# A change to a kernel

A Trainium2 kernel in raw Bass. Each change is traced through the code before it is run; then its result is given, and at the end why.

## The inputs

From the reference program:

~~~python
kernel_name = 'mk_adaln_ffn_d2_seqx_r4_e2e80c'
~~~

The reference program's inputs, by name, type and shape:

~~~text
x: float32 [32, 64, 1024]
cond_512: float32 [32, 128]
L0_cond_weights: float32 [4, 64, 64, 3]
L0_cond_biases: float32 [4, 64]
L0_cond_mod_w: float32 [4, 64, 128]
L0_cond_mod_b: float32 [4, 64]
L0_ffn_A: float32 [64, 16, 1024]
L0_ffn_B: float32 [64, 1024, 16]
L0_ffn_Wr: float32 [64, 1024]
L1_cond_weights: float32 [4, 64, 64, 3]
L1_cond_biases: float32 [4, 64]
L1_cond_mod_w: float32 [4, 64, 128]
L1_cond_mod_b: float32 [4, 64]
L1_ffn_qweight: int32 [128, 1024]
L1_ffn_scales: float32 [1024, 1]
L1_ffn_zeros: float32 [1024, 1]
L1_ffn_bias: float32 [1024]
~~~

## The kernel

This version passes the check below. Parts that the changes do not touch are left out, as marked.

~~~python
from contextlib import ExitStack
import numpy as np
import concourse.bass as bass
import concourse.mybir as mybir
F32 = mybir.dt.float32
F32R = mybir.dt.float32r
I32 = mybir.dt.int32
ALU = mybir.AluOpType
ACT = mybir.ActivationFunctionType
AX = mybir.AxisListType
class Buffers:
    pass
B, C, D = 32, 64, 1024
STYLE = 128
P = 128
NPAIR = B // 2
H = D // 2
DOWN_PAIRS, R_PAIRS, E_PAIRS = 3, 4, 4
NE, RANK = 64, 16
KR = NE * RANK
GROUPS = ((0, 384), (384, 768), (768, NE + KR))
KT = D // P
TAPS = 3
LAYERS = 4
SCALE = 1.0 / float(np.sqrt(C * TAPS ** 2))
# ... lines 26 to 31 left out
def program(nc, t):
    with ExitStack() as outer:
        def sem(name):
            return outer.enter_context(nc.semaphore(name))
        def tensor(stack, name, shape, dt):
            return stack.enter_context(nc.sbuf_tensor(name, shape, dt))
        conv_ps = [outer.enter_context(nc.psum_tensor(f"conv_ps{i}", [P, 512], F32)) for i in range(2)]
        fold_ps = [outer.enter_context(nc.psum_tensor(f"fold_ps{i}", [P, 512], F32)) for i in range(2)]
        prod_ps = [outer.enter_context(nc.psum_tensor(f"prod_ps{i}", [P, 512], F32)) for i in range(2)]
        turn_ps = [outer.enter_context(nc.psum_tensor(f"turn_ps{i}", [P, 512], F32)) for i in range(2)]
        ident = tensor(outer, "ident", [P, P], F32)
# ... lines 43 to 46 left out
        fold2_hi, fold2_lo = tensor(outer, "fold2_hi", [P, 6 * C], F32R), tensor(outer, "fold2_lo", [P, 6 * C], F32R)
        down_T = tensor(outer, "down_T", [P, DOWN_PAIRS, C], F32)
        style_tab = tensor(outer, "style_tab", [P, LAYERS, B], F32)
# ... lines 50 to 54 left out
        S = Buffers()
        S.link = sem("link")
        S.edges_clear = sem("edges_clear")
        S.edges_loaded = sem("edges_loaded")
        S.edges_copied = sem("edges_copied")
        S.ident_ready = sem("ident_ready")
        S.eps_ready = sem("eps_ready")
        S.pool_link = sem("pool_link")
        S.style_loaded, S.taps_loaded, S.cols_loaded = sem("style_loaded"), sem("taps_loaded"), sem("cols_loaded")
        S.w1_loaded, S.f3_loaded, S.w2_loaded = sem("w1_loaded"), sem("f3_loaded"), sem("w2_loaded")
        S.down_loaded, S.up_loaded, S.turn_loaded = sem("down_loaded"), sem("up_loaded"), sem("turn_loaded")
        S.down_blurred, S.up_blurred, S.turn_blurred = sem("down_blurred"), sem("up_blurred"), sem("turn_blurred")
        S.hi = {g: sem(f"hi_{g}") for g in ("w1", "f3", "f2", "turn", "w2", "down")}
        S.lo = {g: sem(f"lo_{g}") for g in ("w1", "f3", "f2", "turn", "w2", "down")}
        S.down_ready = sem("down_ready")
        S.scale3_ready = sem("scale3_ready")
        S.a_hi_ready, S.a_lo_ready = sem("a_hi_ready"), sem("a_lo_ready")
        S.style_done = sem("style_done")
# ... lines 73 to 78 stand in the diff
        S.inner_ready = sem("inner_ready")
        S.root_ready = sem("root_ready")
        S.bias4_ready = sem("bias4_ready")
        S.edge_ready = sem("edge_ready")
        S.edge_done = sem("edge_done")
        S.edges_done = sem("edges_done")
        S.fold3_done = sem("fold3_done")
        S.fold_in_hi = sem("fold_in_hi")
        S.fold_in_ready = sem("fold_in_ready")
        S.fold3_ready = sem("fold3_ready")
        S.fold2_done = sem("fold2_done")
        S.fold3_hi = sem("fold3_hi")
        S.fold2_ready = sem("fold2_ready")
        S.fold2_lo = sem("fold2_lo")
        S.sums_reduced = sem("sums_reduced")
        S.cond_done = sem("cond_done")
        S.cond_out = sem("cond_out")
        S.fold2_hi = sem("fold2_hi")
        S.xin_loaded0 = sem("xin_loaded0")
        S.xin_loaded1 = sem("xin_loaded1")
        S.layer1_done = sem("layer1_done")
        S.xin_hi = sem("xin_hi")
        S.xin_split = sem("xin_split")
        S.cond_ready = sem("cond_ready")
        S.layer1_scaled = sem("layer1_scaled")
        S.layer1_hi = sem("layer1_hi")
        S.layer1_ready = sem("layer1_ready")
        S.turned = sem("turned")
        S.xt_hi = sem("xt_hi")
        S.xt_ready = sem("xt_ready")
        S.x1_ready = sem("x1_ready")
        S.hidden_done = sem("hidden_done")
        S.gated = sem("gated")
        S.gated_turned = sem("gated_turned")
        S.hgt_ready = sem("hgt_ready")
        S.out_done = sem("out_done")
        S.top_max = sem("top_max")
        S.exp_ready = sem("exp_ready")
        S.hgt_hi = sem("hgt_hi")
        S.tail = sem("tail")
        S.res_loaded = sem("res_loaded")
        S.slot_loaded = [sem(f"slot_loaded{k}") for k in range(SLOTS)]
        S.rowsum_done = sem("rowsum_done")
        S.rowsum_read = sem("rowsum_read")
        S.biased = sem("biased")
        S.y_ready = sem("y_ready")
        S.x1_stored = sem("x1_stored")
        S.quant_loaded = sem("quant_loaded")
        S.consts_loaded = sem("consts_loaded")
        S.ident_clear = sem("ident_clear")
        S.spread_ready = sem("spread_ready")
        S.y_stored = sem("y_stored")
        S.last_stored = sem("last_stored")
        S.quant_ready = sem("quant_ready")
        S.nibble_ready = sem("nibble_ready")
        S.b_hi_ready = sem("b_hi_ready")
        S.b_lo_ready = sem("b_lo_ready")
        S.a_loaded = [sem(f"a_loaded{k}") for k in range(KT)]
        S.b_loaded = [sem(f"b_loaded{k}") for k in range(KT)]
        x_pairs, out_pairs = t["x"], t["out"]
        def low(out, whole, hi):
            return nc.vector.tensor_tensor(out, whole, hi.bitcast(F32), ALU.subtract)
        link_count = [0]
        def link(v, ins):
            link_count[0] += 1
            ins.then_inc(S.link, 1)
            v.wait_ge(S.link, link_count[0])
# ... lines 146 to 156 left out
        def setup_inputs(stack, L, s):
            T = lambda n, s: tensor(stack, f"L{L}_{n}", s, F32)
# ... lines 159 to 164 left out
        def setup_kept(stack, L, s):
            T = lambda n, s: tensor(stack, f"L{L}_{n}", s, F32)
# ... lines 167 to 170 left out
        def setup_down(stack, L, s):
            T = lambda n, s: tensor(stack, f"L{L}_{n}", s, F32)
            s.down_three = T("down_three", [P, 4, C])
            s.down_raw, s.down_sum = T("down_raw", [P, 4, C]), T("down_sum", [P, 2, C])
        def setup_up(stack, L, s):
            T = lambda n, s: tensor(stack, f"L{L}_{n}", s, F32)
            s.up_sum, s.up = T("up_sum", [P, 2, C]), T("up", [P, 6, C])
            s.style_sq = T("style_sq", [P, LAYERS, B])
# ... lines 179 to 184 stand in the diff
            s.w2_raw, s.turn = T("w2_raw", [P, 2 * P]), T("turn", [P, 8, C])
            s.w2_hi, s.w2_lo = T("w2_hi", [P, 2, P], F32R), T("w2_lo", [P, 2, P], F32R)
            s.turn_hi, s.turn_lo = T("turn_hi", [P, 4, P], F32R), T("turn_lo", [P, 4, P], F32R)
            s.down_hi, s.down_lo = T("down_hi", [P, 5 * C], F32R), T("down_lo", [P, 5 * C], F32R)
            s.x_edge = T("x_edge", [P, 2, B, 4])
            s.edge, s.edge_hi, s.edge_lo = [None] * 4, [None] * 4, [None] * 4
            for i in range(2):
                n = 4 - i
                s.edge[i], s.edge_hi[i], s.edge_lo[i] = T(f"side{i}", [P, 2, n, B]), T(f"side_hi{i}", [P, 2, n, B], F32R), T(f"side_lo{i}", [P, 2, n, B], F32R)
                s.edge[i + 2], s.edge_hi[i + 2], s.edge_lo[i + 2] = s.edge[i], s.edge_hi[i], s.edge_lo[i]
            s.scaled = T("side_scaled", [P, 2, 3, B])
        mod_b = lambda s, l: s.cols[:, l:l + 1]
        bias_of = lambda s, l: s.cols[:, LAYERS + l:LAYERS + l + 1]
        def first_loads(sp, L, s):
# ... lines 199 to 208 stand in the diff
        def edge_loads(sp, s, samples):
            src = x_scratch.rearrange("p (two c) (f j) -> c (p two) f j", two=2, f=2)[:, samples, :, :]
            with nc.allow_non_contiguous_dma(reason="a few words of each row"):
# ... lines 212 to 216 left out
        def edge_copies(v, s, bufs):
            v.wait_ge(S.x1_ready, 2 * NPAIR + 1)
# ... lines 219 to 234 left out
        def squares_tensor(pe, L, s):
# ... lines 236 to 239 left out
            last.then_inc(S.squares_done, 1)
        def inner_tensor(pe, L, s, step):
            pe.wait_ge(S.inner_ready, 2 * L + step + 1)
            nc.tensor.matmul(inner_ps[L][:, step * B:(step + 1) * B], s.wsum_T[:, LAYERS + step].rearrange("i two o -> i (two o)"),
                             (s.bias2, s.inner)[step][0:C, :], start=True, stop=True).then_inc(S.inner_done, 1)
        TURN_TILES = ((4, 7), (0, 3), (6, 5), (2, 1))
        flat2 = lambda w: w[:, :, :].rearrange("p q m -> p (q m)")
# ... lines 247 to 253 left out
        def tile_hi(L, s, group):
            hi, _, raw = tile_group(s, group)
            scale = SCALE if group in ("w1", "f3", "w2") else 1.0
            nc.scalar.activation(hi, raw, ACT.Identity, scale=scale).then_inc(S.hi[group], 1)
        def raw_lo(v, L, s, group):
            hi, lo, raw = tile_group(s, group)
            v.wait_ge(S.hi[group], L + 1)
            nc.vector.scalar_tensor_tensor(out=lo, in0=raw, scalar=SCALE, in1=hi.bitcast(F32), op0=ALU.mult, op1=ALU.subtract).then_inc(S.lo[group], 1)
        def blurred_lo(pool, L, s, group):
            hi, lo, blurred = tile_group(s, group)
            pool.wait_ge(S.hi[group], L + 1)
            nc.gpsimd.tensor_tensor(lo, blurred, hi.bitcast(F32), ALU.subtract).then_inc(S.lo[group], 1)
        def act_down(act, L, s):
            act.wait_ge(S.down_blurred, L + 1)
            nc.scalar.activation(down_T[:, :, :], s.down[:, 1:4, :], ACT.Identity).then_inc(S.down_ready, 1)
        def act_root(act, L, s):
            act.wait_ge(S.squares_done, L + 1)
            if L == 0:
# ... lines 272 to 277 stand in the diff
            ins.then_inc(S.pool_link, 1)
            pool.wait_ge(S.pool_link, pool_links[0])
        def fold_pads(pool, s):
            G = nc.gpsimd
            G.memset(s.down[:, 0:5:4, :], 0.0)
            pool_link(pool, G.memset(s.up[:, 0:6:5, :], 0.0))
        def turn_pads(pool, s):
            G = nc.gpsimd
            G.memset(s.turn_raw[:, 0:3, :], 0.0)
            pool_link(pool, G.memset(s.turn_raw[:, 8:11, :], 0.0))
        def blur_down(pool, L, s):
            G = nc.gpsimd
            pool.wait_ge(S.down_loaded, 16 * (L + 1))
            pool_link(pool, G.tensor_scalar(s.down_three[:, :, :], s.down_raw[:, :, :], 3 * SCALE / 8, None, ALU.mult))
            pool_link(pool, G.tensor_scalar(s.down_raw[:, :, :], s.down_raw[:, :, :], SCALE / 8, None, ALU.mult))
            G.tensor_tensor(s.down[:, 1:4:2, :], s.down_three[:, 0:4:3, :], s.down_raw[:, 1:3, :], ALU.add)
            pool_link(pool, G.tensor_tensor(s.down_sum[:, :, :], s.down_three[:, 1:3, :], s.down_raw[:, 0:4:3, :], ALU.add))
            G.tensor_tensor(s.down[:, 2, :], s.down_sum[:, 0, :], s.down_sum[:, 1, :], ALU.add).then_inc(S.down_blurred, 1)
        def blur_up(pool, L, s):
            G = nc.gpsimd
            pool.wait_ge(S.up_loaded, 16 * (L + 1))
            pool_link(pool, G.tensor_scalar(s.up[:, 1:5, :], s.up[:, 1:5, :], SCALE / 4, None, ALU.mult))
            G.tensor_tensor(s.up_sum[:, 0, :], s.up[:, 3, :], s.up[:, 1, :], ALU.add)
            pool_link(pool, G.tensor_tensor(s.up_sum[:, 1, :], s.up[:, 2, :], s.up[:, 4, :], ALU.add))
            pool_link(pool, G.tensor_scalar(s.up_sum[:, :, :], s.up_sum[:, :, :], 3.0, None, ALU.mult))
            G.tensor_tensor(s.up[:, 2:4, :], s.up_sum[:, :, :], s.up[:, 2:4, :], ALU.add).then_inc(S.up_blurred, 1)
        def blur_turn(pool, L, s):
            G = nc.gpsimd
            pool.wait_ge(S.turn_loaded, 16 * (L + 1))
# ... lines 307 to 310 left out
            pool_link(pool, G.tensor_scalar(s.turn_in[:, :, :], s.turn_in[:, :, :], 3.0, None, ALU.mult))
            for tile, (first, second) in enumerate(TURN_TILES):
                two = slice(first, second + 1, second - first) if second > first else slice(first, second - 1 if second else None, second - first)
                last = G.tensor_tensor(s.turn[:, 2 * tile:2 * tile + 2, :], s.turn_in[:, two, :], s.turn_out[:, two, :], ALU.add)
            last.then_inc(S.turn_blurred, 1)
        def sums_vector(v, L, s):
            V = nc.vector
            v.wait_ge(S.taps_loaded, 16 * (L + 1))
# ... lines 319 to 329 stand in the diff
            v.wait_ge(S.cols_loaded, 16 * (L + 1))
            for l in range(LAYERS):
                last = V.tensor_scalar(style_tab[:, l, :], tables_ps[L][:, 64 + l * B:64 + (l + 1) * B], mod_b(s, l), None, ALU.add)
            link(v, last)
            v.sem_inc(S.style_tab_ready, 1)
            V.tensor_tensor(s.style_sq[:, :, :], style_tab[:, :, :], style_tab[:, :, :], ALU.mult).then_inc(S.style_sq_ready, 1)
# ... lines 336 to 344 stand in the diff
            link(v, V.tensor_scalar(s.newton[:, :], s.newton[:, :], -0.5, 1.5, ALU.mult, ALU.add))
            link(v, V.tensor_tensor(demod, demod, s.newton[:, :], ALU.mult))
            st, de = (lambda l: style_tab[:, l, :]), (lambda l: demod_tab[:, l, :])
            bi = lambda l: bias_of(s, l)
            V.tensor_tensor(scale3[:, :], de(2), st(3), ALU.mult).then_inc(S.scale3_ready, 1)
# ... lines 350 to 355 stand in the diff
        def inner_vector(v, L, s, step):
            V = nc.vector
            v.wait_ge(S.inner_done, 2 * L + step + 1)
            if step == 0:
                link(v, V.tensor_tensor(s.inner[:, :], inner_ps[L][:, 0:B], scale3[:, :], ALU.mult))
                V.scalar_tensor_tensor(out=s.inner[:, :], in0=s.inner[:, :], scalar=SCALE, in1=s.bias3[:, :], op0=ALU.mult, op1=ALU.add).then_inc(S.inner_ready, 1)
            else:
                link(v, V.scalar_tensor_tensor(out=bias4[:, :], in0=inner_ps[L][:, B:2 * B], scalar=SCALE, in1=demod_tab[:, 3, :], op0=ALU.mult, op1=ALU.mult))
                V.tensor_scalar(bias4[:, :], bias4[:, :], bias_of(s, 3), None, ALU.add).then_inc(S.bias4_ready, 1)
        def edge_tensor(pe, L, s, layer):
# ... lines 366 to 369 left out
            pe.wait_ge(S.lo[("w1", "turn", "w2", "down")[layer]], L + 1)
# ... lines 371 to 382 left out
        def edge_vector(v, L, s, step):
# ... lines 384 to 441 left out
        def conv_buffers(b):
            T = lambda n, s, d=F32R: tensor(outer, n, s, d)
# ... lines 444 to 458 left out
        def act_fold_start(act, c, bufs, first=False):
# ... lines 460 to 467 left out
        def dve_fold_start(v, c, bufs):
            for a in range(2):
                v.wait_ge(S.fold_in_hi, 2 * c + a + 1)
                nc.vector.scalar_tensor_tensor(out=bufs.v_lo[:, :, a, :], in0=down_T[:, :, :], scalar=at(scale3, c, a, bufs),
                                               in1=bufs.v_hi[:, :, a, :].bitcast(F32), op0=ALU.mult, op1=ALU.subtract).then_inc(S.fold_in_ready, 1)
        def pe_fold3(pe, c, bufs, first=False):
# ... lines 474 to 479 left out
            hi, lo = flat(bufs.v_hi), flat(bufs.v_lo)
# ... lines 481 to 487 left out
        def act_fold3(act, c, bufs, first=False):
# ... lines 489 to 496 left out
        def dve_fold3(v, c, bufs):
            v.wait_ge(S.fold3_hi, 2 * c + 2)
            for a in range(2):
                nc.vector.scalar_tensor_tensor(out=bufs.r_lo[:, :, a, :], in0=fold3_out(a), scalar=at(scale2, c, a, bufs),
                                               in1=bufs.r_hi[:, :, a, :].bitcast(F32), op0=ALU.mult, op1=ALU.subtract).then_inc(S.fold3_ready, 1)
        FOLD2 = [(0, 0, 0), (2, 0, 1), (4, 0, 2), (1, 1, 1), (3, 1, 2)]
        def pe_fold2(pe, c, bufs, first=False):
# ... lines 504 to 515 left out
        def act_fold2(act, c, bufs, first=False):
# ... lines 517 to 520 left out
            blocks = fold_ps[1][:, :].rearrange("p (q o) -> p q o", o=C)
            hi = bufs.e_hi
# ... lines 523 to 526 left out
        def dve_fold2(v, c, bufs):
            flat = lambda ap: ap.rearrange("p q a m -> p (q a) m")
            blocks = fold_ps[1][:, :].rearrange("p (q o) -> p q o", o=C)
            v.wait_ge(S.fold2_hi, 2 * c + 1)
            lo = bufs.e_lo
# ... lines 532 to 535 left out
        def act_split(act, c, a, bufs, first=False):
# ... lines 537 to 543 left out
        def dve_split(v, c, a, bufs, first=False):
# ... lines 545 to 552 left out
        def pe_layer1(pe, c, a, bufs, first=False):
            pe.wait_ge(S.xin_split, 2 * c + a + 1)
            if first:
                pe.wait_ge(S.lo["w1"], bufs.first_sample // B + 1)
            if not first or bufs.first_sample:
                pe.wait_ge(S.cond_out, 2 * c + a - 1)
            cut = lambda w: (lambda i: w[a][:, i:i + H])
            products(conv_ps[a][:, :], (0, 1), tiles(w1_hi), tiles(w1_lo), cut(bufs.x_hi), cut(bufs.x_lo)).then_inc(S.layer1_done, 1)
        def act_layer1(act, c, a, bufs):
            act.wait_ge(S.layer1_done, 2 * c + a + 1)
            act.nop(nofuse=True)
            ps, hi = conv_ps[a], bufs.h_hi[a]
            nc.scalar.activation(ps[:, :], ps[:, :], ACT.Identity, bias=at(bias1, c, a, bufs), scale=at(scale1, c, a, bufs)).then_inc(S.layer1_scaled, 1)
            act.wait_ge(S.layer1_scaled, 2 * c + a + 1)
            nc.scalar.activation(hi[0:C, 1:H + 1], ps[0:C, :], ACT.Identity)
            nc.scalar.activation(hi[C:P, 2:H + 2], ps[C:P, :], ACT.Identity).then_inc(S.layer1_hi, 1)
        def dve_layer1(v, c, a, bufs):
            v.wait_ge(S.layer1_hi, 2 * c + a + 1)
            low(bufs.h_lo[a][0:C, 1:H + 1], conv_ps[a][0:C, :], bufs.h_hi[a][0:C, 1:H + 1])
            low(bufs.h_lo[a][C:P, 2:H + 2], conv_ps[a][C:P, :], bufs.h_hi[a][C:P, 2:H + 2]).then_inc(S.layer1_ready, 1)
        def pe_cond(pe, c, a, bufs):
            if a == 0:
                pe.wait_ge(S.fold2_hi, 2 * c + 2)
                pe.wait_ge(S.fold2_ready, c + 1)
            pe.wait_ge(S.layer1_ready, 2 * c + a + 1)
            cut = lambda w: (lambda q: w[a][:, q:q + H])
            products(conv_ps[a][:, :], (3, 2, 1, 0), tiles(bufs.e_hi[:, :, a, :]), tiles(bufs.e_lo[:, :, a, :]), cut(bufs.h_hi), cut(bufs.h_lo)).then_inc(S.cond_done, 1)
        def act_cond(act, c, a, bufs):
            act.wait_ge(S.cond_done, 2 * c + a + 1)
            act.nop(nofuse=True)
            nc.scalar.activation(bufs.cond[:, a, 1:H - 1], conv_ps[a][:, 1:H - 1], ACT.Identity, bias=at(bias4, c, a, bufs),
                                 scale=at(demod_tab[:, LAYERS - 1, :], c, a, bufs)).then_inc(S.cond_out, 1)
        def act_ends(act, c, a, bufs):
            n = 2 * c + a - bufs.first_sample
            ends = cond_edge[:, :, n:n + 1] if isinstance(n, int) else cond_edge[:, :, bass.ds(n, 1)]
            nc.scalar.activation(bufs.cond[:, a, 0:H:H - 1], ends.rearrange("p s u -> p (s u)"), ACT.Identity).then_inc(S.cond_ready, 1)
# ... lines 589 to 597 left out
        def pe_turn(pe, f, bufs, packed):
            for a in range(2):
                pe.wait_ge(S.cond_ready, 2 * f + a + 1)
                for j in range(4):
                    cols = slice(j, H, 4) if packed else slice(j * P, (j + 1) * P)
                    last = nc.tensor.transpose(turn_ps[a][:, j * P:(j + 1) * P], bufs.cond[:, a, cols], ident[:, :])
                last.then_inc(S.turned, 1)
        def act_turn(act, f, bufs):
            for a in range(2):
                act.wait_ge(S.turned, 2 * f + a + 1)
                nc.scalar.activation(bufs.xt_hi[:, :, a * C:(a + 1) * C], turn_ps[a][:, :].rearrange("p (k o) -> p k o", k=KT),
                                     ACT.Identity).then_inc(S.xt_hi, 1)
        def dve_turn(v, f, bufs):
            for a in range(2):
                v.wait_ge(S.xt_hi, 2 * f + a + 1)
# ... lines 613 to 627 stand in the diff
            last.then_inc(S.hidden_done, 1)
        def pe_gated_turn(pe, f, bufs):
            for n in range(2):
                pe.wait_ge(S.gated, 3 * f + n + 2)
                for j in range(4):
                    last = nc.tensor.transpose(turn_ps[n][:, j * P:(j + 1) * P], bufs.gated[:, n * 512 + j * P:n * 512 + (j + 1) * P], ident[:, :])
                last.then_inc(S.gated_turned, 1)
        def pe_adapter_out(pe, f, bufs, n, first=False):
            pe.wait_ge(S.hgt_ready, 2 * f + 2)
            cols = slice(n * 512, (n + 1) * 512)
# ... lines 638 to 644 left out
        def act_exp(act, f, bufs):
            act.wait_ge(S.top_max, f + 1)
            nc.scalar.activation(bufs.gate_exp[:, :], bufs.scores[:, :], ACT.Exp, bias=bufs.neg_max[:, 0:1]).then_inc(S.exp_ready, 1)
        def act_gated_turn(act, f, bufs):
            for n in range(2):
                act.wait_ge(S.gated_turned, 2 * f + n + 1)
                nc.scalar.activation(bufs.xt_hi[:, 4 * n:4 * n + 4, :], turn_ps[n][:, :].rearrange("p (k o) -> p k o", k=4),
                                     ACT.Identity).then_inc(S.hgt_hi, 1)
# ... lines 653 to 674 left out
        def dve_gate(v, f, n, bufs):
            v.wait_ge(S.hidden_done, 3 * f + n + 1)
            by_rank = lambda ap: ap.rearrange("p (r k) -> p r k", k=NE)
            first, end = max(GROUPS[n][0], NE), GROUPS[n][1]
# ... lines 679 to 686 left out
        def dve_first_residual(v, f, bufs):
            v.wait_ge(S.res_loaded, 16 * (f + 1))
            for n in range(2):
                cols = slice(n * 512, (n + 1) * 512)
# ... lines 691 to 702 left out
        def pe_quant(pe, f, n, bufs, apart=False):
# ... lines 704 to 707 left out
            cols = slice(n * 512, (n + 1) * 512)
# ... lines 709 to 715 left out
        def dve_second_residual(v, f, bufs, last=False):
# ... lines 717 to 732 left out
        set0, set1 = Buffers(), Buffers()
        conv = Buffers()
        conv_buffers(conv)
        level0 = ExitStack()
        buf0 = level_buffers(conv, 0)
        T0 = lambda n, s, d=F32: tensor(level0, n, s, d)
        buf0.a_hi = T0("a_hi", [P, KT, NE + KR], F32R)
        with ExitStack() as stage:
            a_raw = tensor(stage, "a_raw", [P, KT, NE + KR], F32)
        buf0.a_lo = T0("a_lo", [P, KT, NE + KR], F32R)
        buf0.scores, buf0.rest, buf0.rest2 = T0("scores", [P, NE]), T0("rest", [P, NE]), T0("rest2", [P, NE])
        buf0.chosen = buf0.rest
        buf0.gate_exp, buf0.gate, buf0.top = T0("gate_exp", [P, NE]), T0("gate", [P, NE]), T0("top", [P, 2 * 8])
        buf0.neg_max, buf0.norm = T0("neg_max", [P, 1]), T0("norm", [P, 3])
        buf0.cond = T0("cond0", [P, 2, H])
# ... lines 748 to 751 left out
        buf0.b_hi = T0("b_hi", [P, KT, D], F32R)
# ... lines 753 to 759 left out
        buf0.b_lo = T0("b_lo", [P, KT, D], F32R)
        buf0.xt, buf0.res = T0("xt0", [P, KT, 2, P], F32R), T0("res0", [P, D])
        buf0.xt_hi, buf0.xt_lo = buf0.xt[:, :, 0, :], buf0.xt[:, :, 1, :]
        setup_inputs(level0, 1, set1)
        setup_kept(level0, 1, set1)
        buf0.gated = buf0.cond[:, :, :].rearrange("p a h -> p (a h)")
# ... lines 766 to 790 left out
        def act_a(act, first, end):
            act_chunks(act, first, end, S.a_loaded, a_raw, buf0.a_hi, S.a_hi_ready)
        def act_b(act, first, end):
            act_chunks(act, first, end, S.b_loaded, b_raw, buf0.b_hi, S.b_hi_ready)
        def dve_a(v, first, end):
            for k in range(first, end):
                v.wait_ge(S.a_hi_ready, k + 1)
                low(buf0.a_lo[:, k, :], a_raw[:, k, :], buf0.a_hi[:, k, :]).then_inc(S.a_lo_ready, 1)
        def dve_b(v, first, end):
            for k in range(first, end):
                v.wait_ge(S.b_hi_ready, k + 1)
                low(buf0.b_lo[:, k, :], b_raw[:, k, :], buf0.b_hi[:, k, :]).then_inc(S.b_lo_ready, 1)
# ... lines 803 to 807 left out
        def act_nibbles(act, first, end):
            for k in range(first, end):
                act.wait_ge(S.nibble_ready, k + 1)
                nc.scalar.activation(quant[:, k, :], nibble[k % 2][:, :], ACT.Identity).then_inc(S.quant_ready, 1)
# ... lines 812 to 818 left out
        block = outer.enter_context(nc.Block())
        @block.sync
# ... lines 821 to 828 stand in the diff
                sp.dma_start(a_raw[:, k, :], t["adapter_in"][:, k, :]).then_inc(S.a_loaded[k], 16)
            sp.wait_ge(S.xin_split, 2)
# ... lines 831 to 833 left out
            sp.wait_ge(S.down_ready, 1)
            for group in ("w1", "f3", "f2", "turn", "w2", "down"):
                sp.wait_ge(S.lo[group], 1)
# ... lines 837 to 839 left out
            sp.dma_start(set1.f3_raw[:, :], t["L1_f3"]).then_inc(S.f3_loaded, 16)
            sp.dma_start(set1.cols[:, :], t["L1_cols"]).then_inc(S.cols_loaded, 16)
# ... lines 842 to 848 left out
            sp.dma_start(set1.down_raw[:, :, :], t["L1_down"]).then_inc(S.down_loaded, 16)
            sp.dma_start(set1.up[:, 1:5, :], t["L1_up"]).then_inc(S.up_loaded, 16)
            sp.wait_ge(S.xin_split, 2 * NPAIR + 2)
            sp_load(sp, NPAIR + 1, False)
            sp.wait_ge(S.hidden_done, 3 * NPAIR)
            sp.dma_start(set1.turn_raw[:, 3:8, :], t["L1_turn"]).then_inc(S.turn_loaded, 16)
            sp.dma_start(packed[:, :], t["L1_ffn_qweight"]).then_inc(S.quant_loaded, 16)
            sp.dma_start(set1.w2_raw[:, :], t["L1_w2"]).then_inc(S.w2_loaded, 16)
# ... lines 857 to 870 left out
                sp.dma_start(out_pairs[NPAIR - 1][:, n * 512:(n + 1) * 512], buf1[(END - 1) % SLOTS].res[:, n * 512:(n + 1) * 512]).then_inc(S.last_stored, 16)
            sp.wait_ge(S.last_stored, 32)
# ... lines 873 to 895 stand in the diff
                pool.dma_start(x_scratch[i], buf0.res[:, :]).then_inc(S.x1_stored, 16)
                pool.wait_ge(S.x1_stored, 16 * i + 16)
# ... lines 898 to 901 left out
            fold_pads(pool, set1)
# ... lines 903 to 906 left out
            pool.wait_ge(S.hidden_done, 3 * NPAIR)
# ... lines 908 to 912 left out
            pool.wait_ge(S.x1_ready, 2 * NPAIR + 1)
# ... lines 914 to 918 left out
            def add_bias(slot, loads):
                b = buf1[slot]
                pool.wait_ge(S.slot_loaded[slot], 16 * loads)
                nc.gpsimd.tensor_tensor(b.res[:, :], b.res[:, :], b.bias[:, :], ALU.add).then_inc(S.biased, 1)
# ... lines 923 to 928 left out
            pool.wait_ge(S.edges_done, 2)
# ... lines 930 to 943 left out
                    load_residual(f + SLOTS, f % SLOTS)
            pool.wait_ge(S.y_stored, 16 * (NPAIR - 1))
# ... lines 946 to 975 stand in the diff
                pe_gated_turn(pe, i, buf0)
# ... lines 977 to 984 stand in the diff
            first_pair(0, True)
            with pe.Fori(1, NPAIR - 2) as i:
# ... lines 987 to 1004 left out
            pe.wait_ge(S.bias4_ready, 2)
# ... lines 1006 to 1077 left out
        def _(act):
            def edge_tiles(L, s):
                act.wait_ge(S.turn_blurred, L + 1)
                tile_hi(L, s, "turn")
                act.wait_ge(S.w2_loaded, 16 * (L + 1))
                tile_hi(L, s, "w2")
                tile_hi(L, s, "down")
            def ready(L):
                act.wait_ge(S.bias4_ready, L + 1)
                act.wait_ge(S.edges_done, L + 1)
            def split(c, bufs, first=False):
                for a in range(2):
                    act_split(act, c, a, bufs, first)
# ... lines 1091 to 1139 stand in the diff
                    act_cond(act, c, a, buf0)
                    act_ends(act, c, a, buf0)
                split(c + 1, buf0)
# ... lines 1143 to 1149 left out
            tile_hi(1, set1, "w1")
            act.wait_ge(S.f3_loaded, 32)
            tile_hi(1, set1, "f3")
            act_gated_turn(act, f, buf0)
            for a in range(2):
                act_cond(act, c, a, buf0)
                act_ends(act, c, a, buf0)
            split(NPAIR, buf1[NPAIR % SLOTS], True)
            act_root(act, 1, set1)
            act_down(act, 1, set1)
            act.wait_ge(S.up_blurred, 2)
            tile_hi(1, set1, "f2")
            nc.scalar.preload_act_table(ACT.Exp)
            slot = lambda f: buf1[f % SLOTS]
            f, c = NPAIR - 1, NPAIR
            act_fold_start(act, c, slot(c), True)
            act.wait_ge(S.tables_ready, 2)
            first_step(f, False, slot(c))
            act_fold_start(act, c + 1, slot(c + 1))
            act_gated_turn(act, f, buf0)
            act.wait_ge(S.bias4_ready, 2)
# ... lines 1171 to 1237 left out
        def _(v):
            v.sem_inc(S.x1_ready, 1)
# ... lines 1240 to 1244 left out
            def split(c, bufs, first=False):
                for a in range(2):
                    dve_split(v, c, a, bufs, first)
            dve_pads(v, conv)
            sums_vector(v, 0, set0)
# ... lines 1250 to 1295 stand in the diff
            first_pair(0, True)
            with v.Fori(1, NPAIR - 2) as i:
# ... lines 1298 to 1300 left out
            dve_fold_start(v, c, buf0)
# ... lines 1302 to 1405 left out
def level_arrays(cond, w, biases, mod_w, mod_b):
# ... lines 1407 to 1409 left out
    cols = np.concatenate([twice(mod_b).T, twice(biases).T], axis=1)
# ... lines 1411 to 1430 left out
    for L in range(2):
# ... lines 1432 to 1455 left out
~~~

## The check

Each version is built for the chip and then run in the instruction-level simulator with its race detector on. The run must end, and the outputs must be finite and agree with the reference within bounds. A version can fail by a data race, a semaphore race, a deadlock, NaN or inf, wrong values, a read of memory that it has not written, or a refusal by the build. The simulator fills memory that was never written with NaN and refuses most reads of bytes that still belong to an earlier tile. The race detector takes semaphore waits and drains, with what follows from them, as order. Queue order serves between TensorE's matmuls and transposes, except in the row-tile case below; on another engine it does not order a compute instruction's write after an earlier compute instruction's read, whatever the distance. It also counts as data races, when nothing orders them, two engines on one PSUM bank and 32-partition quadrant, reads included; two matmuls from different row tiles of one tiling mode into one bank and quadrant; and two Pool instructions in which different Q7 cores both read or both write the same 16 partitions, the cores being counted from each operand's start partition. A wait on an engine's compute instruction covers its earlier compute instructions. Most reads of SBUF or PSUM bytes last written under another tensor's name are refused, padding included.

## Change 1, to the kernel above

~~~diff
--- before.py
+++ after.py
@@ -73,6 +73,9 @@
         S.style_sq_ready = sem("style_sq_ready")
         S.style_tab_ready = sem("style_tab_ready")
         S.pads_ready = sem("pads_ready")
+        S.tiles_cleared = sem("tiles_cleared")
+        S.three_ready = sem("three_ready")
+        S.head_blurred = {g: sem(f"head_blurred_{g}") for g in ("down", "f2", "turn")}
         S.squares_done = sem("squares_done")
         S.tables_ready = sem("tables_ready")
         S.inner_done = sem("inner_done")
@@ -179,6 +182,8 @@
             s.var, s.root, s.newton = T("var", [P, LAYERS * B]), T("root", [P, LAYERS * B]), T("newton", [P, LAYERS * B])
         def setup_turn(stack, L, s):
             T = lambda n, s: tensor(stack, f"L{L}_{n}", s, F32)
+            if not L:
+                s.three = T("three", [P, P])
             s.turn_raw, s.turn_out, s.turn_in = T("turn_raw", [P, 11, C]), T("turn_out", [P, 8, C]), T("turn_in", [P, 8, C])
         def setup_edges(stack, L, s):
             T = lambda n, s, d=F32: tensor(stack, f"L{L}_{n}", s, d)
@@ -199,10 +204,6 @@
             sp.dma_start(s.head[:, :], t[f"L{L}_head"]).then_inc(S.style_loaded, 16)
             sp.dma_start(s.taps[:, :, :, :], t[f"L{L}_taps"]).then_inc(S.taps_loaded, 16)
             sp.dma_start(s.w1_raw[:, :], t[f"L{L}_w1"]).then_inc(S.w1_loaded, 16)
-        def fold_loads(sp, L, s):
-            sp.dma_start(s.down_raw[:, :, :], t[f"L{L}_down"]).then_inc(S.down_loaded, 16)
-            sp.dma_start(s.f3_raw[:, :], t[f"L{L}_f3"]).then_inc(S.f3_loaded, 16)
-            sp.dma_start(s.up[:, 1:5, :], t[f"L{L}_up"]).then_inc(S.up_loaded, 16)
         def edge_weight_loads(sp, L, s):
             sp.dma_start(s.turn_raw[:, 3:8, :], t[f"L{L}_turn"]).then_inc(S.turn_loaded, 16)
             sp.dma_start(s.w2_raw[:, :], t[f"L{L}_w2"]).then_inc(S.w2_loaded, 16)
@@ -272,6 +273,58 @@
                 act.wait_ge(S.eps_ready, 1)
             nc.scalar.activation(s.root[:, :], tables_ps[L][:, 256:256 + LAYERS * B], ACT.Sqrt, bias=eps_col[:, 0:1],
                                  scale=SCALE * SCALE).then_inc(S.root_ready, 1)
+        head_ps = {"down": fold_ps[1], "f2": prod_ps[1], "turn": prod_ps[0]}
+        def head_blur(pe, s, group):
+            if group == "down":
+                pe.wait_ge(S.down_loaded, 16)
+                pe.wait_ge(S.ident_ready, 1)
+                pe.wait_ge(S.three_ready, 1)
+                steps = [(s.three, s.down_raw[:, 0:2, :], 0), (s.three, s.down_raw[:, 2:4, :], 1), (ident, s.down_raw[:, 1:2, :], 0),
+                         (ident, s.down_raw[:, 0:1, :], 1), (ident, s.down_raw[:, 3:4, :], 1), (ident, s.down_raw[:, 2:3, :], 2)]
+            elif group == "f2":
+                pe.wait_ge(S.up_loaded, 16)
+                steps = [(ident, s.up[:, 1:5, :], 0), (s.three, s.up[:, 1:3, :], 1), (s.three, s.up[:, 3:5, :], 1)]
+            else:
+                pe.wait_ge(S.turn_loaded, 16)
+                raw = s.turn_raw[:, 3:8, :]
+                steps = [(ident, raw, 0), (s.three, raw, 1), (s.three, raw, 2), (ident, raw, 3)]
+            for i, (w, blocks, first) in enumerate(steps):
+                n = blocks.shape[1]
+                last = nc.tensor.matmul(head_ps[group][:, first * C:(first + n) * C], w[:, :], blocks.rearrange("p q c -> p (q c)"),
+                                        start=(i == 0), stop=(i == len(steps) - 1), skip_group_check=True)
+            last.then_inc(S.head_blurred[group], 1)
+        def head_tile(s, group):
+            return {"f2": (fold2_hi[:, C:5 * C], fold2_lo[:, C:5 * C], head_ps["f2"][:, 0:4 * C], SCALE / 4),
+                    "turn": (flat2(s.turn_hi), flat2(s.turn_lo), flat2(s.turn), 1.0),
+                    "down": (s.down_hi[:, C:4 * C], s.down_lo[:, C:4 * C], flat2(down_T), 1.0)}[group]
+        def head_hi(act, s, group):
+            hi, _, whole, scale = head_tile(s, group)
+            if group == "down":
+                act.wait_ge(S.down_ready, 1)
+            elif group == "turn":
+                act.wait_ge(S.turn_blurred, 1)
+            else:
+                act.wait_ge(S.head_blurred[group], 1)
+            nc.scalar.activation(hi, whole, ACT.Identity, scale=scale).then_inc(S.hi[group], 1)
+        def head_turn(act, s):
+            act.wait_ge(S.head_blurred["turn"], 1)
+            blocks = head_ps["turn"][:, :].rearrange("p (h j c) -> p h j c", h=2, j=4)
+            for n, two in enumerate((slice(0, 4, 3), slice(2, 0, -1))):
+                last = nc.scalar.activation(s.turn[:, 4 * n:4 * n + 4, :].rearrange("p (h j) c -> p h j c", h=2), blocks[:, ::-1, two, :],
+                                            ACT.Identity, scale=SCALE / 4)
+            last.then_inc(S.turn_blurred, 1)
+        def head_lo(v, s, group):
+            v.wait_ge(S.hi[group], 1)
+            v.wait_ge(S.tiles_cleared, 1)
+            hi, lo, whole, scale = head_tile(s, group)
+            if scale == 1.0:
+                last = low(lo, whole, hi)
+            else:
+                last = nc.vector.scalar_tensor_tensor(out=lo, in0=whole, scalar=scale, in1=hi.bitcast(F32), op0=ALU.mult, op1=ALU.subtract)
+            last.then_inc(S.lo[group], 1)
+        def head_down(act, s):
+            act.wait_ge(S.head_blurred["down"], 1)
+            nc.scalar.activation(flat2(down_T), head_ps["down"][:, 0:DOWN_PAIRS * C], ACT.Identity, scale=SCALE / 8).then_inc(S.down_ready, 1)
         pool_links = [0]
         def pool_link(pool, ins):
             pool_links[0] += 1
@@ -319,11 +372,13 @@
             if L:
                 link(v, V.tensor_reduce(s.wsum_T[:, LAYERS:, 0, :], s.taps[:, 2:4, :, :], AX.X, ALU.add))
             link(v, V.tensor_tensor(s.squares[:, :, :, :], s.taps[:, :, :, :], s.taps[:, :, :, :], ALU.mult))
-            last = V.tensor_reduce(s.wsum_T[:, 0:LAYERS, 0, :], s.squares[:, :, :, :], AX.X, ALU.add)
-            if not L:
-                last = V.tensor_reduce(s.wsum_T[:, LAYERS:, 0, :], s.taps[:, 2:4, :, :], AX.X, ALU.add)
-            link(v, last)
-            V.tensor_copy(s.wsum_T[:, :, 1, :], s.wsum_T[:, :, 0, :])
+            link(v, V.tensor_reduce(s.wsum_T[:, 0:LAYERS, 0, :], s.squares[:, :, :, :], AX.X, ALU.add))
+            end = LAYERS + 2 if L else LAYERS
+            V.tensor_copy(s.wsum_T[:, 0:end, 1, :], s.wsum_T[:, 0:end, 0, :])
+        def tap_sums_vector(v, s):
+            V = nc.vector
+            link(v, V.tensor_reduce(s.wsum_T[:, LAYERS:, 0, :], s.taps[:, 2:4, :, :], AX.X, ALU.add))
+            V.tensor_copy(s.wsum_T[:, LAYERS:, 1, :], s.wsum_T[:, LAYERS:, 0, :])
         def style_vector(v, L, s):
             V = nc.vector
             v.wait_ge(S.style_done, L + 1)
@@ -336,9 +391,15 @@
         def tables_vector(v, L, s):
             n = L + 1
             V = nc.vector
-            v.wait_ge(S.root_ready, n)
             demod = demod_tab[:, :, :].rearrange("o l b -> o (l b)")
+            if not L:
+                v.wait_ge(S.squares_done, 1)
+            else:
+                v.wait_ge(S.root_ready, n)
             V.tensor_scalar(s.var[:, :], tables_ps[L][:, 256:256 + LAYERS * B], SCALE * SCALE, EPS, ALU.mult, ALU.add)
+            if not L:
+                raw_lo(v, 0, s, "f3")
+                v.wait_ge(S.root_ready, n)
             link(v, V.reciprocal(demod, s.root[:, :]))
             link(v, V.tensor_tensor(s.newton[:, :], demod, demod, ALU.mult))
             link(v, V.tensor_tensor(s.newton[:, :], s.newton[:, :], s.var[:, :], ALU.mult))
@@ -350,6 +411,12 @@
             V.tensor_tensor(scale1[:, :], de(0), de(1), ALU.mult)
             V.tensor_scalar(bias1[:, :], de(1), bi(0), None, ALU.mult)
             V.tensor_tensor(scale2[:, :], st(1), st(2), ALU.mult).then_inc(S.tables_ready, 1)
+            if L:
+                bias_vector(v, L, s)
+        def bias_vector(v, L, s):
+            V = nc.vector
+            st = lambda l: style_tab[:, l, :]
+            bi = lambda l: bias_of(s, l)
             V.tensor_scalar(s.bias2[:, :], st(2), bi(1), 2.0, ALU.mult, ALU.mult).then_inc(S.inner_ready, 1)
             V.tensor_scalar(s.edge2[:, :], st(2), bi(1), -0.25, ALU.mult, ALU.mult)
             link(v, V.tensor_scalar(s.bias3[:, :], st(3), bi(2), None, ALU.mult))
@@ -613,15 +680,32 @@
                 low(bufs.xt_lo[:, :, a * C:(a + 1) * C], turn_ps[a][:, :].rearrange("p (k o) -> p k o", k=KT),
                     bufs.xt_hi[:, :, a * C:(a + 1) * C]).then_inc(S.xt_ready, 1)
         hidden_ps = (prod_ps[0], prod_ps[1], turn_ps[1])
-        def pe_hidden(pe, f, n, bufs, first=False):
+        def pe_hidden_hi(pe, f, n, bufs):
             if n == 0:
                 pe.wait_ge(S.xt_ready, 2 * f + 2)
                 pe.wait_ge(S.x1_ready, 2 * f + 1)
             cols = slice(*GROUPS[n])
             out = hidden_ps[n][:, 0:cols.stop - cols.start]
             for k in range(KT):
-                if first and n == 0:
+                if n == 0:
+                    pe.wait_ge(S.a_hi_ready, k + 1)
+                for w in (bufs.xt_hi, bufs.xt_lo):
+                    nc.tensor.matmul(out, w[:, k, :], bufs.a_hi[:, k, cols], start=(k == 0 and w is bufs.xt_hi), stop=False)
+        def pe_hidden_lo(pe, f, n, bufs):
+            cols = slice(*GROUPS[n])
+            out = hidden_ps[n][:, 0:cols.stop - cols.start]
+            for k in range(KT):
+                if n == 0:
                     pe.wait_ge(S.a_lo_ready, k + 1)
+                last = nc.tensor.matmul(out, bufs.xt_hi[:, k, :], bufs.a_lo[:, k, cols], start=False, stop=(k == KT - 1))
+            last.then_inc(S.hidden_done, 1)
+        def pe_hidden(pe, f, n, bufs):
+            if n == 0:
+                pe.wait_ge(S.xt_ready, 2 * f + 2)
+                pe.wait_ge(S.x1_ready, 2 * f + 1)
+            cols = slice(*GROUPS[n])
+            out = hidden_ps[n][:, 0:cols.stop - cols.start]
+            for k in range(KT):
                 nc.tensor.matmul(out, bufs.xt_hi[:, k, :], bufs.a_hi[:, k, cols], start=(k == 0), stop=False)
                 nc.tensor.matmul(out, bufs.xt_hi[:, k, :], bufs.a_lo[:, k, cols], start=False, stop=False)
                 last = nc.tensor.matmul(out, bufs.xt_lo[:, k, :], bufs.a_hi[:, k, cols], start=False, stop=(k == KT - 1))
@@ -821,8 +905,10 @@
         def _(sp):
             first_loads(sp, 0, set0)
             sp.dma_start(set0.cols[:, :], t["L0_cols"]).then_inc(S.cols_loaded, 16)
+            sp.dma_start(set0.down_raw[:, :, :], t["L0_down"]).then_inc(S.down_loaded, 16)
             sp_load(sp, 0, True)
-            fold_loads(sp, 0, set0)
+            sp.dma_start(set0.f3_raw[:, :], t["L0_f3"]).then_inc(S.f3_loaded, 16)
+            sp.dma_start(set0.up[:, 1:5, :], t["L0_up"]).then_inc(S.up_loaded, 16)
             sp.dma_start(set0.x_edge[:, :, :, :], t["x_edge"]).then_inc(S.edges_loaded, 16)
             edge_weight_loads(sp, 0, set0)
             for k in range(KT):
@@ -873,23 +959,22 @@
         @block.gpsimd
         def _(pool):
             nc.gpsimd.memset(eps_col[:, :], EPS).then_inc(S.eps_ready, 1)
-            fold_pads(pool, set0)
-            turn_pads(pool, set0)
             nc.gpsimd.memset(ident[:, :], 0.0).then_inc(S.ident_clear, 1)
             pool.wait_ge(S.ident_clear, 1)
             nc.gpsimd.affine_select(out=ident[:, :], in_=ident[:, :], compare_op=ALU.not_equal, fill=1.0, base=0,
                                     pattern=[[-1, P]], channel_multiplier=1).then_inc(S.ident_ready, 1)
+            pool.wait_ge(S.ident_ready, 1)
+            nc.gpsimd.tensor_scalar(set0.three[:, :], ident[:, :], 3.0, None, ALU.mult).then_inc(S.three_ready, 1)
+            for w in (fold2_hi, fold2_lo):
+                nc.gpsimd.memset(w[:, :].rearrange("p (q c) -> p q c", c=C)[:, 0:6:5, :].bitcast(F32), 0.0)
+            for w in (set0.down_hi, set0.down_lo):
+                clear = nc.gpsimd.memset(w[:, :].rearrange("p (q c) -> p q c", c=C)[:, 0:5:4, :].bitcast(F32), 0.0)
+            clear.then_inc(S.tiles_cleared, 1)
             nc.gpsimd.memset(spread[:, :, :], 0.0).then_inc(S.ident_clear, 1)
             pool.wait_ge(S.ident_clear, 2)
-            pool.wait_ge(S.ident_ready, 1)
             for rows in (slice(0, C), slice(C, P)):
                 nc.gpsimd.tensor_copy(spread[rows, 1, :], ident[rows, rows]).then_inc(S.spread_ready, 1)
             pool.wait_ge(S.spread_ready, 2)
-            blur_down(pool, 0, set0)
-            blur_up(pool, 0, set0)
-            blur_turn(pool, 0, set0)
-            for group in ("f2", "turn", "down"):
-                blurred_lo(pool, 0, set0, group)
             pool.dma_start(buf0.res[:, :], x_pairs[0]).then_inc(S.res_loaded, 16)
             def next_residual(i):
                 pool.wait_ge(S.x1_ready, 2 * i + 3)
@@ -946,30 +1031,44 @@
         @block.tensor
         def _(pe):
             style_tensor(pe, 0, set0)
+            head_blur(pe, set0, "down")
             squares_tensor(pe, 0, set0)
-            for a in range(2):
-                pe_layer1(pe, 0, a, buf0, True)
+            pe_layer1(pe, 0, 0, buf0, True)
+            head_blur(pe, set0, "f2")
+            pe_layer1(pe, 0, 1, buf0, True)
+            pe_fold3(pe, 0, buf0, True)
+            head_blur(pe, set0, "turn")
+            inner_tensor(pe, 0, set0, 0)
+            pe_fold2(pe, 0, buf0, True)
+            pe.wait_ge(S.lo["turn"], 1)
             edge_tensor(pe, 0, set0, 0)
-            pe_fold3(pe, 0, buf0, True)
-            inner_tensor(pe, 0, set0, 0)
+            inner_tensor(pe, 0, set0, 1)
+            pe_cond(pe, 0, 0, buf0)
             edge_tensor(pe, 0, set0, 1)
-            pe_fold2(pe, 0, buf0, True)
-            inner_tensor(pe, 0, set0, 1)
+            pe_cond(pe, 0, 1, buf0)
             edge_tensor(pe, 0, set0, 2)
-            pe_cond(pe, 0, 0, buf0)
-            edge_tensor(pe, 0, set0, 3)
-            pe_cond(pe, 0, 1, buf0)
             pe.wait_ge(S.ident_ready, 1)
             pe.wait_ge(S.spread_ready, 2)
             def first_step(i, first, conv=buf0):
                 c = i + 1
                 second = conv is not buf0
                 pe_layer1(pe, c, 0, conv, second)
-                pe_turn(pe, i, buf0, False)
-                pe_layer1(pe, c, 1, conv)
-                pe_fold3(pe, c, conv, second)
-                pe_hidden(pe, i, 0, buf0, first)
-                pe_fold2(pe, c, conv, second)
+                if first:
+                    edge_tensor(pe, 0, set0, 3)
+                    pe_layer1(pe, c, 1, conv)
+                    pe_fold3(pe, c, conv)
+                    pe_turn(pe, i, buf0, False)
+                    for n in range(3):
+                        pe_hidden_hi(pe, i, n, buf0)
+                    pe_fold2(pe, c, conv)
+                    for n in range(3):
+                        pe_hidden_lo(pe, i, n, buf0)
+                else:
+                    pe_turn(pe, i, buf0, False)
+                    pe_layer1(pe, c, 1, conv)
+                    pe_fold3(pe, c, conv, second)
+                    pe_hidden(pe, i, 0, buf0)
+                    pe_fold2(pe, c, conv, second)
             def first_products(i, first=False, conv=buf0):
                 c = i + 1
                 pe_cond(pe, c, 0, conv)
@@ -977,8 +1076,9 @@
                 pe_cond(pe, c, 1, conv)
             def first_pair(i, first):
                 first_step(i, first)
-                for n in (1, 2):
-                    pe_hidden(pe, i, n, buf0)
+                if not first:
+                    for n in (1, 2):
+                        pe_hidden(pe, i, n, buf0)
                 first_products(i)
                 for n in range(2):
                     pe_adapter_out(pe, i, buf0, n, first)
@@ -1091,49 +1191,61 @@
             nc.scalar.preload_act_table(ACT.Sqrt)
             act.wait_ge(S.w1_loaded, 16)
             tile_hi(0, set0, "w1")
+            head_down(act, set0)
             act.wait_ge(S.pads_ready, 1)
             split(0, buf0, True)
             act.wait_ge(S.f3_loaded, 16)
             tile_hi(0, set0, "f3")
             act_root(act, 0, set0)
-            act_down(act, 0, set0)
-            act.wait_ge(S.up_blurred, 1)
-            tile_hi(0, set0, "f2")
             act_fold_start(act, 0, buf0, True)
-            edge_tiles(0, set0)
+            head_hi(act, set0, "f2")
             act.wait_ge(S.tables_ready, 1)
             act_layer1(act, 0, 0, buf0)
             act_fold3(act, 0, buf0, True)
             act_layer1(act, 0, 1, buf0)
-            act_a(act, 0, 1)
+            head_turn(act, set0)
+            head_hi(act, set0, "turn")
             act_fold2(act, 0, buf0, True)
+            act.wait_ge(S.w2_loaded, 16)
+            tile_hi(0, set0, "w2")
+            head_hi(act, set0, "down")
             split(1, buf0)
-            act_a(act, 1, 5)
-            ready(0)
+            act.wait_ge(S.bias4_ready, 1)
+            act_a(act, 0, 2)
             act_cond(act, 0, 0, buf0)
-            act_ends(act, 0, 0, buf0)
-            act_a(act, 5, 7)
+            act_a(act, 2, 4)
             act_cond(act, 0, 1, buf0)
-            act_ends(act, 0, 1, buf0)
+            act_fold_start(act, 1, buf0)
+            act_a(act, 4, 5)
+            act.wait_ge(S.edges_done, 1)
+            for a in range(2):
+                act_ends(act, 0, a, buf0)
             nc.scalar.preload_act_table(ACT.Exp)
             def first_step(i, first, conv=buf0):
                 c = i + 1
                 second = conv is not buf0
-                act_turn(act, i, buf0)
                 if first:
-                    act_a(act, 7, KT)
-                act_layer1(act, c, 0, conv)
-                act_fold3(act, c, conv, second)
-                act_layer1(act, c, 1, conv)
-                if first:
-                    act_b(act, 0, 3)
-                act_exp(act, i, buf0)
-                act_fold2(act, c, conv)
-                if first:
-                    act_b(act, 3, KT)
+                    act_a(act, 5, 6)
+                    act_layer1(act, c, 0, conv)
+                    act_turn(act, i, buf0)
+                    act_a(act, 6, KT)
+                    act_fold3(act, c, conv)
+                    act_layer1(act, c, 1, conv)
+                    act_b(act, 0, 4)
+                    act_fold2(act, c, conv)
+                    act_exp(act, i, buf0)
+                    act_b(act, 4, KT)
+                else:
+                    act_turn(act, i, buf0)
+                    act_layer1(act, c, 0, conv)
+                    act_fold3(act, c, conv, second)
+                    act_layer1(act, c, 1, conv)
+                    act_exp(act, i, buf0)
+                    act_fold2(act, c, conv)
             def first_pair(i, first=False):
                 c = i + 1
-                act_fold_start(act, c, buf0)
+                if not first:
+                    act_fold_start(act, c, buf0)
                 first_step(i, first)
                 act_gated_turn(act, i, buf0)
                 for a in range(2):
@@ -1250,46 +1362,62 @@
             style_vector(v, 0, set0)
             raw_lo(v, 0, set0, "w1")
             split(0, buf0, True)
-            raw_lo(v, 0, set0, "f3")
-            edge_vector(v, 0, set0, 0)
             tables_vector(v, 0, set0)
             dve_fold_start(v, 0, buf0)
-            edge_vector(v, 0, set0, 1)
+            tap_sums_vector(v, set0)
+            bias_vector(v, 0, set0)
+            head_lo(v, set0, "f2")
+            edge_vector(v, 0, set0, 0)
             dve_fold3(v, 0, buf0)
+            dve_layer1(v, 0, 0, buf0)
             inner_vector(v, 0, set0, 0)
-            raw_lo(v, 0, set0, "w2")
-            dve_layer1(v, 0, 0, buf0)
-            edge_vector(v, 0, set0, 2)
-            inner_vector(v, 0, set0, 1)
+            head_lo(v, set0, "turn")
             dve_layer1(v, 0, 1, buf0)
             dve_fold2(v, 0, buf0)
+            inner_vector(v, 0, set0, 1)
+            edge_vector(v, 0, set0, 1)
+            split(1, buf0)
+            raw_lo(v, 0, set0, "w2")
+            head_lo(v, set0, "down")
+            dve_a(v, 0, 1)
+            edge_vector(v, 0, set0, 2)
+            dve_fold_start(v, 1, buf0)
+            dve_a(v, 1, 2)
             edge_vector(v, 0, set0, 3)
-            split(1, buf0)
+            dve_a(v, 2, 4)
             edge_vector(v, 0, set0, 4)
-            dve_a(v, 0, 4)
             def first_step(i, first=False, conv=buf0):
                 c = i + 1
-                dve_turn(v, i, buf0)
                 if first:
+                    dve_layer1(v, c, 0, conv)
+                    dve_turn(v, i, buf0)
                     dve_a(v, 4, KT)
-                dve_layer1(v, c, 0, conv)
-                dve_fold3(v, c, conv)
-                dve_layer1(v, c, 1, conv)
+                    dve_fold3(v, c, conv)
+                    dve_layer1(v, c, 1, conv)
+                else:
+                    dve_turn(v, i, buf0)
+                    dve_layer1(v, c, 0, conv)
+                    dve_fold3(v, c, conv)
+                    dve_layer1(v, c, 1, conv)
             def first_gates(i, first=False, conv=buf0):
+                if first:
+                    dve_fold2(v, i + 1, conv)
                 dve_route(v, i, buf0)
                 dve_gate(v, i, 0, buf0)
-                dve_fold2(v, i + 1, conv)
                 if first:
-                    dve_b(v, 0, 4)
+                    dve_b(v, 0, 2)
+                else:
+                    dve_fold2(v, i + 1, conv)
             def first_pair(i, first=False):
                 c = i + 1
-                dve_fold_start(v, c, buf0)
+                if not first:
+                    dve_fold_start(v, c, buf0)
                 first_step(i, first)
                 first_gates(i, first)
                 for n in (1, 2):
                     dve_gate(v, i, n, buf0)
                 if first:
-                    dve_b(v, 4, KT)
+                    dve_b(v, 2, KT)
                 dve_gated_turn(v, i, buf0)
                 split(c + 1, buf0)
                 dve_first_residual(v, i, buf0)
~~~

### Trace

1. Hunks in order.
 - New semaphores `tiles_cleared`, `three_ready`, `head_blurred[g]`.
 - `setup_turn`: new `three` [128,128] F32 for L 0, 512 bytes a partition.
 - `fold_loads` removed; its three DMAs move inline.
 - New `head_*` helpers: PE blurs in `fold_ps[1]`, `prod_ps[1]`, `prod_ps[0]`, evacuated by ACT and DVE.
 - `sums_vector` split; `tap_sums_vector` takes the sums at wsum_T 4:6.
 - `tables_vector`: for L 0 waits `squares_done`, computes f3's low part, then waits `root_ready`; `bias_vector` split off.
 - `pe_hidden` gains hi and lo halves for the first pair.
 - Sync: `L0_down` loads earlier.
 - Pool: level 0 `fold_pads`, `turn_pads`, `blur_down`, `blur_up`, `blur_turn`, `blurred_lo` removed; builds `three`, clears pads of `fold2_hi/lo` and `down_hi/lo`.
 - PE, ACT, DVE: level 0 and first pair reordered.

2. Down blur values. Steps: 3·raw[0:2] into blocks 0,1 with start; 3·raw[2:4] into 1,2; then raw1 to 0, raw0 to 1, raw3 to 1, raw2 to 2. Does the second matmul treat block 2 properly? The start clears the bank's bits, so block 1 adds and block 2 overwrites, per the Trainium skill's PSUM page. Results: 3r0+r1, 3r1+r0+3r2+r3, 3r3+r2. The old pool code gave the same for down 1, 2, 3, with SCALE/8. Equal.

3. f2 blur. Identity gives u1..u4 in blocks 0..3; 3·(u1,u2) and 3·(u3,u4) both go to blocks 1,2. Block 1 = u2+3u1+3u3, block 2 = u3+3u2+3u4. The old `up_sum` code: up[2] = 3(u3+u1)+u2, up[3] = 3(u2+u4)+u3. Equal, 256 columns, target `fold2_hi[:, C:5C]`.

4. Turn blur. Raw blocks r0..r4 at offsets 0,1,2,3 with weights 1,3,3,1: the last covers blocks 3..7, so 8·64 = 512 columns, one bank. Permutation: h reversed, j in (0,3) gives 4,7,0,3; j in (2,1) gives 6,5,2,1. `TURN_TILES` is (4,7),(0,3),(6,5),(2,1). It matches. The padding blocks of `turn_raw` are no longer read at level 0, since the PE reads only 3:8.

5. Pads. Are blocks 0 and 5 of `fold2_hi` and 0 and 4 of `down_hi` written before the PE reads? Pool memsets end in `clear.then_inc(S.tiles_cleared, 1)`; DVE does `v.wait_ge(S.tiles_cleared, 1)` before incrementing `S.lo[group]`. For the edges, `edge_tensor` waits `S.lo[...]` at L+1. `pe_fold2`'s own wait on f2 is left out; `head_lo` f2 precedes `dve_fold3` on DVE, and a wait on later DVE work covers it. `three` is read after `pe.wait_ge(S.three_ready, 1)`.

6. PSUM evacuation. `fold_ps[1]` is read by `head_down` and later rewritten by `pe_fold2`; that needs fold-3 results derived from `down_T`, so ACT's read is ordered. `prod_ps[0]` is read by `head_turn`, and `lo["turn"]` is waited on by PE before `edge_tensor(0)`. The banks of `tables_ps` and `inner_ps` are in left-out lines, so clashes there stay undecided.

7. `wsum_T`. For L 0, `end` = 4, so only the square sums are copied early. `tap_sums_vector` writes 4:6 before `bias_vector`'s increment of `inner_ready`, for which `inner_tensor` waits. A wait on that instruction covers the earlier copy.

8. First-pair ordering. PE: layer1(1,0), edge 3, layer1(1,1) waiting `cond_out` 2, fold3(1), turn(0), three hi groups, fold2(1), three lo groups. ACT converts both conds, fold_start(1), chunks 0..4, then chunk 5, layer1(1,0), turn(0), chunks 6,7. PE's `a_hi_ready` 8 comes before ACT blocks on fold3; DVE does layer1(1,0), turn, low chunks 4..7. No cycle here. The three hidden groups occupy separate banks `prod_ps[0]`, `prod_ps[1]`, `turn_ps[1]`, and fold2 between them does not clear their bits.

9. Removed blocks and their increments. Pool level 0 used to give:
 - `blur_down`: `.then_inc(S.down_blurred, 1)`
 - `blur_up`: `.then_inc(S.up_blurred, 1)`
 - `blur_turn`: `last.then_inc(S.turn_blurred, 1)`
 - `blurred_lo`: `S.lo[group]` for f2, turn, down.
 What replaces them? `head_lo` increments `S.lo[group]`; `head_turn` ends `last.then_inc(S.turn_blurred, 1)`; so those totals stay 1 after level 0. `head_down` increments `S.down_ready`, keeping the sync wait at 1. `head_blur` increments only `S.head_blurred[group]`. Nothing printed now increments `down_blurred` or `up_blurred` in level 0.

10. Who waits for those two at level 1? `act_down(act, 1, set1)` runs `act.wait_ge(S.down_blurred, L + 1)`, i.e. 2. Next comes `act.wait_ge(S.up_blurred, 2)`. Both lines stand unchanged. Before the change the counts were 1 from level 0 plus 1 from level 1. Now `blur_down(pool, 1, set1)` gives 1 in total. Could the level 1 pool call be missing its increment or double it? The function has one increment of 1; the call sits in left-out, unchanged lines, and the old total of at least 2 included the removed one. A spare increment elsewhere would be needed to reach 2, and none is printed.

11. Consequence: after `act_root(act, 1, set1)`, ACT stays at `down_blurred >= 2` with value 1. `S.down_ready` never reaches 2, the f2 tile of level 1 is not made, and `act_fold_start(NPAIR)` never runs; PE, DVE and the stores of the second level wait behind it. Other level 1 counts: `turn_blurred` 2 is reached, `hi` and `lo` 2 reached. Only the two blur counts are short.

12. Weighing. The level 0 arithmetic, pads and orders close where printed; an aliasing of `tables_ps` with a head bank is possible but unseen. The missing increments are certain on every schedule. Forecast: ACT hangs at level 1 in `act_down`, a deadlock.

Verdict before the run: it deadlocks (chance of passing: 7 in 100).

### Result

The version failed with a data race.

~~~text
PsumBankConflict: PSUM bank conflict (core 0): Activation READ(turn_ps0) and the earlier DVE READ(turn_ps0) both use PSUM bank 6, partitions 0-31, and nothing orders them: the earlier instruction is DVE instruction #34 and engine Activation is only synchronized with DVE instructions through #30.
Prior Instruction I-3874 : DVE TensorScalarPtr wait:S[squares_done]>=1 out=[dt.float32@L0_var_set:[[128, 128], [1, 128]]] in=[dt.float32@turn_ps0_set+256:[[512, 128], [1, 128]], 0.001736111111111111, 0.00000001] op0=AluOpType.mult reverse0=False op1=AluOpType.add reverse1=False apply_transpose=False is_tensor_scalar_addr=False is_scalar_tensor_tensor=False is_tensor_tensor_scan=False negate_second_output=False 
Current Instruction I-2754 : ACT Activation wait:S[eps_ready]>=1 out=[dt.float32@L0_root_set:[[128, 128], [1, 128]]] in=[dt.float32@turn_ps0_set+256:[[512, 128], [1, 128]], dt.float32@eps_col_set:[[1, 128], [1, 1]], 0.001736111111111111, 0] func=ActivationFunctionType.Sqrt  update:S[root_ready]++1
~~~

## Trying a fix

The message names two readers of PSUM bank 6. DVE instruction #34, in `tables_vector`, reads `turn_ps0` at +256 into `s.var` after `squares_done>=1`. ACT's Sqrt in `act_root` reads the same words into `s.root`. ACT is synchronized with DVE only through #30, and two reads on different engines collide too. Formerly DVE waited for `root_ready`, which that Sqrt increments; the new branch `v.wait_ge(S.squares_done, 1)` removed this order for level 0. The `s.var` read must follow `root_ready`, while the SBUF-only `raw_lo` can stay ahead of it. Steps 9 to 11 also hold: level 0 increments neither `down_blurred` nor `up_blurred`, yet level 1 waits for 2. Using both as the `head_blurred` semaphores of "down" and "f2" restores the totals for every waiter.

~~~diff
--- before.py
+++ after.py
@@ -76,5 +76,5 @@
         S.tiles_cleared = sem("tiles_cleared")
         S.three_ready = sem("three_ready")
-        S.head_blurred = {g: sem(f"head_blurred_{g}") for g in ("down", "f2", "turn")}
+        S.head_blurred = {"down": S.down_blurred, "f2": S.up_blurred, "turn": sem("head_blurred_turn")}
         S.squares_done = sem("squares_done")
         S.tables_ready = sem("tables_ready")
@@ -394,11 +394,7 @@
             demod = demod_tab[:, :, :].rearrange("o l b -> o (l b)")
             if not L:
-                v.wait_ge(S.squares_done, 1)
-            else:
-                v.wait_ge(S.root_ready, n)
+                raw_lo(v, 0, s, "f3")
+            v.wait_ge(S.root_ready, n)
             V.tensor_scalar(s.var[:, :], tables_ps[L][:, 256:256 + LAYERS * B], SCALE * SCALE, EPS, ALU.mult, ALU.add)
-            if not L:
-                raw_lo(v, 0, s, "f3")
-                v.wait_ge(S.root_ready, n)
             link(v, V.reciprocal(demod, s.root[:, :]))
             link(v, V.tensor_tensor(s.newton[:, :], demod, demod, ALU.mult))
~~~

DVE now reads the tables bank after the Sqrt has completed. ACT makes f3's high part before `act_root`, so the earlier `raw_lo` cannot block. Each blur count reaches 1 from PE and 2 from Pool; the level 1 loads follow `down_ready` and `lo`, hence ACT's level 0 waits, so no increment races. The remaining risk is a bank clash or wait in left-out lines that the first stop hid, which keeps the forecast moderately favourable. Chance of passing: 70 in 100.

The patched version passed the check.

The run confirms that the two hunks together pass; neither was tested alone, and the patched version was not run on a chip. It cures the bank conflict, giving up only the overlap of level 0's `s.var` read with the Sqrt; f3's early low part stays. The Pool share of each blur count rests on a call in left-out lines. Lowering ACT's two level 1 thresholds to 1, in place of the shared semaphores, might also have served if no left-out line waits for the old totals.

## Why change 1 failed

Two engines on one PSUM bank and quadrant conflict, reads included; this stands in the stated check and in the Trainium skill's PSUM page. Before the change, the wait for the ACT reader's own increment protected the DVE read. A wait for at least a count also needs increments that add up to that count, so removing a producer lowers what later waits can reach. On a chip, that page reports that overlapping ScalarE and VectorE reads raised `PSUM_COLLISION` and mostly returned wrong data on trn2.

The trace in hindsight. Step 1 listed the moved wait but left out the `s.var` read between the two waits, and no later step tested it. Step 6 left clashes on `tables_ps` undecided because its bank is in left-out lines, and step 12 thought only of aliasing with a head bank. For this clash the bank number was not needed: `act_root` and `tables_vector` print the same slice expression. Asking who else reads it would have shown the conflict.

Steps 9 to 11 describe a second fault that the printed code supports. It was not run, because the race stopped the version first, and the patched version supplies the missing increments. Step 11's words that `turn_blurred` 2 and `hi` and `lo` 2 are reached hold only as a count of the increments in the code. With ACT held in `act_down`, `tile_hi(1, set1, "f2")` never runs, so `hi["f2"]` stays at 1. The level 1 turn load waits for `hidden_done` at `3 * NPAIR`, which needs later ACT work, so `turn_blurred` stays at 1 too. Step 12's claim that the level 0 "orders close where printed" is false, since both unordered reads are printed. Its forecast of a deadlock missed the race, which comes at level 0, before any level 1 wait.

To carry over. When a wait on another engine's PSUM reader is replaced by a wait on the producer, check whether that reader uses the same bank and quadrant and whether anything else still orders the two, since two reads also conflict. When a producer block is removed, also recount every later threshold on its semaphores.
